# A change to a kernel

A Trainium2 kernel in raw Bass. Each change is traced through the code before it is run; then its result is given, and at the end why.

## The inputs

From the reference program:

~~~python
kernel_name = 'mk_metaformer_d1_conv_nhwc256_r4_10b186'
~~~

The reference program's inputs, by name, type and shape:

~~~text
x: float32 [32, 16, 16, 64]
L0_conv_w_q: float32 [1, 1, 64, 256]
L0_conv_w_k: float32 [1, 1, 64, 256]
L0_conv_w_v: float32 [1, 1, 64, 256]
L0_conv_w_local: float32 [3, 3, 256, 256]
L0_conv_b_local: float32 [256]
L0_conv_w_out: float32 [1, 1, 256, 64]
L0_conv_b_out: float32 [64]
L0_ffn_Wg: float32 [64, 8]
L0_ffn_bg: float32 [8]
L0_ffn_W1: float32 [8, 64, 256]
L0_ffn_b1: float32 [8, 256]
L0_ffn_W2: float32 [8, 256, 64]
L0_ffn_b2: float32 [8, 64]
~~~

## The kernel

This version passes the check below. Parts that the changes do not touch are left out, as marked.

~~~python
import itertools
import numpy as np
import concourse.bass as bass
from concourse import mybir
from contextlib import ExitStack
F32 = mybir.dt.float32
F16 = mybir.dt.float16
U32 = mybir.dt.uint32
ACT = mybir.ActivationFunctionType
ALU = mybir.AluOpType
AX = mybir.AxisListType
B, HI, WI, C = 32, 16, 16, 64
HEADS, DK, WSZ = 8, 32, 8
HC = HEADS * DK
E, HID = 8, 256
P = 128
WT = WSZ * WSZ
NT = B * HI * WI // P
TG = 4
NG = NT // TG
GT = TG * P
IG = GT // (HI * WI)
PAIRS = HEADS // 2
# ... lines 24 to 26 left out
KH = HID // P
BT = 2 * TG
CLS = E * (E - 1) // 2
# ... lines 30 to 43 stand in the diff
XS = 16.0
WS = 16.0
def at(g, per, extra):
# ... lines 47 to 57 left out
def wait(eng, sem, value):
    if value > 0:
        eng.wait_ge(sem, value)
# ... lines 61 to 64 left out
QT = NT // 4
LOADS = (0, QT // 2, QT, 2 * QT, 3 * QT, NT)
LAST = NG + 3
# ... lines 68 to 73 stand in the diff
              index=(13, 13), classes=(13, 14), tanh=15, ranks=15, ranks_out=15, weights=16, place=17,
              send=(18, 19, 20, 21, 22, 23, 24, 25))
PLANS = {b: STEADY for b in range(3)}
PLANS[3] = dict(STEADY, send=(18, 19, 20, 20, 21, 21, 22, 22))
PLANS[4] = dict(STEADY, top=(12, 12), index=(12, 12), classes=(13, 13), tanh=14, ranks=14, ranks_out=14, weights=15, place=15,
# ... lines 79 to 93 stand in the diff
def tiles_of(b):
    return range(TG * BATCH[b][0], TG * (BATCH[b][0] + BATCH[b][1]))
def program(nc, x, w_q, w_k, w_v, w_local, b_local, w_out, b_out, wg, bg, w1, b2, w2b1, cst, cst16, rows_hbm, out):
    ctx = ExitStack()
    with ctx:
        def sb(name, shape, dt=F32):
            return ctx.enter_context(nc.sbuf_tensor(name, shape, dt))
        def sem(name):
            return ctx.enter_context(nc.semaphore(name))
        ident = sb("ident", [P, P])
# ... lines 104 to 107 left out
        cst_sb = sb("cst_sb", [P, 6, CLS])
        seq16 = sb("seq16", [P, 2, P], F16)
        ones32 = sb("ones32", [P, CLS])
# ... lines 111 to 130 left out
        wrec = sb("wrec", [P, E, REC])
        wg_sb = sb("wg_sb", [P, E])
        wg_hl = sb("wg_hl", [P, 2, E], F16)
        x_sb = sb("x_sb", [P, NT, C])
        rowb = sb("rowb", [P, NT, ROW])
        st = sb("st", [P, NT, 6])
        mean = sb("mean", [P, NT])
        rstd = sb("rstd", [P, NT])
# ... lines 139 to 145 left out
        bd = sb("bd", [P, 2, TG * 2, 2, WT])
        bt = sb("bt", [P, 2, TG * 2, P])
        aa = sb("aa", [P, 2, PAIRS, GT])
        sc = sb("sc", [P, 2, HEADS, WT])
        pe_ = sb("pe_", [P, 2, HEADS, WT])
        pn = sb("pn", [P, 2, HEADS * WT])
        pt = sb("pt", [P, 2, PAIRS, P])
# ... lines 153 to 156 left out
        ys = sb("ys", [P, 2, GT])
        cv32 = ys[:].rearrange("p b t -> p (b t)")[0:C, 0:TAPS * C]
# ... lines 159 to 164 stand in the diff
        gx = sb("gx", [P, 2, BT, 2, E])
        xs2 = sb("xs2", [P, BT * P], F16)
        lg = sb("lg", [P, BT, E])
        top = sb("top", [P, BT, 8])
# ... lines 169 to 173 left out
        cid = sb("cid", [P, 3, BT])
        oh = sb("oh", [P, BT + 1, CLS], F16)
        rk = sb("rk", [P, BT + 1, CLS])
        pr_ = sb("pr_", [P, BT, CLS])
# ... lines 178 to 188 stand in the diff
        w1s = wl[:, 0:E * HID].rearrange("p (e n) -> p e n", e=E)
        b2s = wl[:, E * HID:E * (HID + C)].rearrange("p (e c) -> p e c", e=E)
        rec16 = wrec[:].bitcast(F16)
        row16 = rowb[:].bitcast(F16)
        x1 = rowb[:, :, C:2 * C]
        def records(flat, first, count):
# ... lines 195 to 208 stand in the diff
        wqk_in = sem("wqk_in")
        wv_in = sem("wv_in")
# ... lines 211 to 276 left out
        stats2_ready = sem("stats2_ready")
        ln2_step = sem("ln2_step")
        ln2_ready = sem("ln2_ready")
# ... lines 280 to 285 left out
        route_step = sem("route_step")
        gap_ready = sem("gap_ready")
        tanh_ready = sem("tanh_ready")
        weights_ready = sem("weights_ready")
        class_ready = sem("class_ready")
# ... lines 291 to 301 stand in the diff
        row_in = [sem(f"row_in{i}") for i in range(SLOTS)]
        xt3_done = sem("xt3_done")
        xt3_ready = sem("xt3_ready")
        wcur_ready = sem("wcur_ready")
        hid_done = sem("hid_done")
        gelu_ready = sem("gelu_ready")
        ffn2_done = sem("ffn2_done")
        comb_step = sem("comb_step")
        comb_ready = sem("comb_ready")
        stored = [sem(f"stored{i}") for i in range(LANES)]
# ... lines 312 to 326 left out
        xtb = [banks[2], banks[3]]
        outb = [banks[4], banks[7]]
        vlb = [banks[4], banks[3], banks[4]]
        vltb = [banks[3], banks[4], banks[3]]
# ... lines 331 to 340 stand in the diff
                skip_runtime_bounds_check_because="the table is written on the chip from counts that lie in this range")
            return values
        @block.sync
        def _(sp):
            def load_x(k):
                tiles = slice(LOADS[k], LOADS[k + 1])
                sp.dma_start(x_sb[:, tiles, :], x_tiles[:, tiles, :]).then_inc(x_in[k], 16)
            sp.dma_start(wq_sb[:], w_q[0, 0]).then_inc(wqk_in, 16)
            sp.dma_start(wk_sb[:], w_k[0, 0]).then_inc(wqk_in, 16)
            load_x(0)
            sp.dma_start(wv_sb[:], w_v[0, 0]).then_inc(wv_in, 16)
            load_x(1)
            sp.dma_start(rows[0:2, :], b_local.rearrange("(k n) -> k n", n=P)).then_inc(rows_in, 16)
            for k in range(2):
                sp.dma_start(rows[2:3, k * C:(k + 1) * C], b_out.unsqueeze(0)).then_inc(rows_in, 16)
            for k in range(2):
                sp.dma_start(wloc[:, k], w_local.rearrange("a b i o -> i (a b) o")[k * P:(k + 1) * P]).then_inc(wloc_in, 16)
            for k in range(2, len(LOADS) - 1):
                load_x(k)
            sp.dma_start(bg_sb[:], bg.unsqueeze(0).broadcast_to([P, E])).then_inc(ffn_in, 16)
            for h in range(2):
                sp.dma_start(wg_sb[h * C:(h + 1) * C, :], wg).then_inc(ffn_in, 16)
            sp.dma_start(wrec[:, :, R_W2:R_B2], w2b1).then_inc(ffn_in, 16)
            sp.wait_ge(cv_ready, 2)
            sp.dma_start(cv[C:P], cv[0:C]).then_inc(cv_in, 16)
            for h in range(2):
                sp.dma_start(w1s[h * C:(h + 1) * C], w1.rearrange("e c n -> c e n")).then_inc(w1_in, 16)
# ... lines 368 to 388 stand in the diff
            nc.gpsimd.memset(ones32[:], 1.0).then_inc(ident_ready, 1)
            pool.wait_ge(pool_step, 1)
            nc.gpsimd.affine_select(out=ident[:], in_=ident[:], compare_op=ALU.not_equal, fill=1.0, base=0,
                                    pattern=[[-1, P]], channel_multiplier=1).then_inc(ident_ready, 1)
            pool.wait_ge(ident_ready, 2)
            nc.gpsimd.tensor_copy(ident16[:], ident[:]).then_inc(ident_ready, 1)
# ... lines 395 to 398 left out
            for k in range(2):
                rows_k = slice(k * C, (k + 1) * C)
                pool.wait_ge(ident_ready, 5 + k)
                nc.gpsimd.tensor_copy(both16[rows_k], ident16[rows_k, rows_k].unsqueeze(1).broadcast_to([C, 2, C])).then_inc(ident_ready, 1)
            pool.wait_ge(ident_ready, 7)
            nc.gpsimd.memset(xsp[:], 0.0).then_inc(zeroed, 1)
            nc.gpsimd.memset(bd[:], 0.0).then_inc(zeroed, 1)
            nc.gpsimd.memset(half_pow[:], -0.5).then_inc(rows_set, 1)
            nc.gpsimd.memset(zrow[:, 0:2 * C + 2], 0.0).then_inc(rows_set, 1)
            nc.gpsimd.iota(zrow[:, 2 * C + 2:ROW].bitcast(U32), [[0, 2]], base=NOROW, channel_multiplier=0).then_inc(rows_set, 1)
            nc.gpsimd.iota(rowb[:, :, 2 * C + 2:ROW].bitcast(U32), [[P, NT], [0, 2]], base=0, channel_multiplier=1).then_inc(rows_set, 1)
# ... lines 410 to 440 left out
            def token_norm(b, part):
                n = TG * BATCH[b][1]
                lo, hi = tiles_of(b)[0], tiles_of(b)[-1] + 1
                me, qe, mo, qo = (st[:, lo:hi, k] for k in (1, 2, 4, 5))
                m, a, v, r = (vp[:, k, 0:n] for k in range(4))
                if part == 0:
                    wait(pool, stats2_ready, groups(b)[-1] + 1)
                    if b == 0:
                        pool.wait_ge(rows_set, 4)
                    link(nc.gpsimd.tensor_tensor(a, me, mo, ALU.subtract))
                    link(nc.gpsimd.tensor_tensor(v, qe, qo, ALU.add))
                    link(nc.gpsimd.tensor_tensor(m, me, mo, ALU.add))
                    linked()
                    link(nc.gpsimd.tensor_tensor(a, a, a, ALU.mult))
                    linked()
                    link(nc.gpsimd.tensor_scalar(a, a, C / 4.0, C * EPS_T, ALU.mult, ALU.add))
                if part == 1:
                    linked()
                    link(nc.gpsimd.tensor_tensor(v, v, a, ALU.add))
                    linked()
                    link(nc.gpsimd.tensor_tensor(r, v, half_pow[:, 0:n], ALU.pow))
                    linked()
                    link(nc.gpsimd.tensor_tensor(a, r, r, ALU.mult))
                    linked()
                    link(nc.gpsimd.tensor_tensor(a, a, v, ALU.mult))
                if part == 2:
                    linked()
                    link(nc.gpsimd.tensor_scalar(a, a, -0.5 * XS * C ** 0.5, 1.5 * XS * C ** 0.5, ALU.mult, ALU.add))
                    link(nc.gpsimd.tensor_scalar(m, m, -0.5, 0.0, ALU.mult, ALU.add))
                    linked()
# ... lines 471 to 476 stand in the diff
                nc.gpsimd.tensor_tensor(row16[:, tiles, C:2 * C], xn2[:, g % 2], row16[:, tiles, 0:C],
                                        ALU.subtract).then_inc(norm2_ready, 1)
            def send(b, k):
                t = tiles_of(b)[k]
                if k == 0:
                    wait(pool, pos_ready, b + 1)
                    wait(pool, weights_ready, b + 1)
                    wait(pool, norm2_ready, groups(b)[-1] + 1)
                    if b == 0:
# ... lines 486 to 497 stand in the diff
                    for b, k in due("send", g, u):
                        send(b, k)
                    t, v = tile(g, u)
                    if real(t):
# ... lines 502 to 505 left out
                        for k in range(2):
                            ins = nc.gpsimd.tensor_tensor(
                                pn[:, v % 2, :].rearrange("p (a y k c) -> p a k y c", a=PAIRS, k=2, c=WSZ)[:, :, k],
                                pe_[:, v % 2].rearrange("p (a k) (y c) -> p a k y c", k=2, c=WSZ)[:, :, k],
                                rs[:, v % 2, k::2].unsqueeze(2).unsqueeze(3).broadcast_to([P, PAIRS, WSZ, WSZ]), ALU.mult)
                        ins.then_inc(pn_ready, 1)
                        if real(nn):
                            normalise(nn, u)
# ... lines 514 to 523 stand in the diff
            for k in range(LANES):
                pool.wait_ge(stored[k], 16 * len(range(k, BLOCKS, LANES)))
        @block.scalar
        def _(act):
            act.dma_start(wo_h[:], w_out[0, 0].rearrange("(h d) o -> d h o", d=DK)).then_inc(wout_in, 16)
            act.dma_start(wo_sb[:], w_out[0, 0].rearrange("(k i) o -> i k o", i=P)).then_inc(wout_in, 16)
            act.dma_start(cst_sb[:], cst).then_inc(cst_in, 16)
            act.dma_start(seq16[:], cst16).then_inc(cst_in, 16)
            act.wait_ge(wT_done, 1)
            nc.scalar.copy(wqT[:], banks[0][0:DK, :].rearrange("p (h c) -> p h c", h=HEADS)
                           .unsqueeze(2).broadcast_to([DK, HEADS, 2, C])).then_inc(qk_ready, 1)
            act.wait_ge(wT_done, 2)
            nc.scalar.copy(wvTh[:], banks[2][0:DK, :].rearrange("p (h c) -> p h c", h=HEADS)).then_inc(v_ready, 1)
            nc.scalar.copy(wvT[:], banks[3][:, 0:2 * C].rearrange("p (k c) -> p k c", k=2)).then_inc(v_ready, 1)
            act.wait_ge(sq_in, 1)
            nc.scalar.sqrt(vb[:, 0:QT // 2], va[:, 0:QT // 2]).then_inc(sq_done, 1)
            def token_halves(b, k):
                tiles = tiles_of(b)
                wait(act, ln2_ready, b + 1)
                for t in tiles[2 * k:2 * k + 2]:
# ... lines 544 to 546 left out
                    ins = nc.scalar.activation(row16[:, t, 0:C], x1[:, t], ACT.Identity, scale=rstd[:, t:t + 1], bias=nm[:, t:t + 1])
                    if b < LATE:
                        ins = nc.scalar.activation(xn2[:, g % 2, t % TG], x1[:, t], ACT.Identity, scale=rstd[:, t:t + 1],
                                                   bias=nm[:, t:t + 1])
                    if t % TG == TG - 1:
                        ins.then_inc(high2_ready, 1)
# ... lines 553 to 557 left out
            def gate_out(b):
# ... lines 559 to 698 left out
        def _(dve):
# ... lines 700 to 704 left out
            rn = [0]
            def rstep(ins):
                rn[0] += 1
                ins.then_inc(route_step, 1)
                return rn[0]
            def rlink(ins):
                dve.wait_ge(route_step, rstep(ins))
            def variance(eps, lo, hi):
                me, qe, mo, qo = (st[:, lo:hi, k] for k in (1, 2, 4, 5))
# ... lines 714 to 749 left out
            def normalise(g, src, hb):
                b = g % 2
                for v in range(TG):
                    ins = nc.vector.tensor_scalar(xn[:, b, v], src[:, idx(g, TG, v), :], mean[:, bass.ds(idx(g, TG, v), 1)],
# ... lines 754 to 767 left out
            def top_two(b, k):
                wait(dve, lg_ready, b + 1)
                for v in range(k * TG, (k + 1) * TG):
                    ins = nc.vector.max(top[:, v], lg[:, v])
                rstep(ins)
            def top_index(b, k):
                dve.wait_ge(route_step, rn[0])
                for v in range(k * TG, (k + 1) * TG):
                    ins = nc.vector.max_index(topi[:, v], top[:, v], lg[:, v])
                rstep(ins)
            def classes(b, part):
                n = TG * BATCH[b][1]
                one, two = (first2[:, k, 0:n] for k in range(2))
                low, high = (pair[:, k, 0:n] for k in range(2))
# ... lines 782 to 790 left out
                if part == 1:
                    dve.wait_ge(route_step, rn[0])
# ... lines 793 to 795 left out
                    nc.vector.scalar_tensor_tensor(signed, tied, 2.0, fall, ALU.mult, ALU.subtract).then_inc(gap_ready, 1)
# ... lines 797 to 803 left out
                    nc.vector.tensor_tensor(oh[:, 0:n], c2.unsqueeze(2).broadcast_to([P, n, CLS]),
                                            cst_sb[:, 0].unsqueeze(1).broadcast_to([P, n, CLS]), ALU.is_equal).then_inc(class_ready, 1)
            def weights(b):
# ... lines 807 to 810 left out
                nc.vector.tensor_scalar(rowb[:, tiles, 2 * C + 1], th[:, 0:n], -0.5, 0.5, ALU.mult, ALU.add).then_inc(weights_ready, 1)
            def positions(b):
# ... lines 813 to 815 left out
                if b == 0:
                    rstep(nc.vector.tensor_copy(cnt[:], cst_sb[:, 1]))
                dve.wait_ge(route_step, rn[0])
                rlink(nc.vector.tensor_tensor(pr_[:, 0:n], rk[:, 0:n], cnt[:].unsqueeze(1).broadcast_to([P, n, CLS]), ALU.add))
                rstep(nc.vector.tensor_tensor(cnt[:], cnt[:], rk[:, n], ALU.add))
# ... lines 821 to 826 stand in the diff
                    g = t // TG
                    if t % TG == 0:
                        wait(dve, norm2_ready, g - 1)
                    rstep(nc.vector.tensor_scalar(xn2[:, g % 2, t % TG], x1[:, t], rstd[:, t:t + 1], nm[:, t:t + 1], ALU.mult, ALU.add))
            def low_half(g):
                tiles = slice(g * TG, (g + 1) * TG)
                dve.wait_ge(route_step, rn[0])
                wait(dve, norm2_ready, g)
# ... lines 835 to 840 stand in the diff
                    split_g()
                    dve.wait_ge(wvo_done, 1)
                    nc.vector.tensor_scalar(wvo[:], banks[0][:, 0:PAIRS * C].rearrange("p (a c) -> p a c", a=PAIRS),
                                            WS, None, ALU.mult).then_inc(wvo_ready, 1)
                if is_step(g, 3):
# ... lines 846 to 848 left out
                    nc.vector.tensor_tensor(wg_hl[:, 1], wg_sb[:], wg_hl[:, 0], ALU.subtract).then_inc(gatew_ready, 1)
                    nc.vector.memset(oh[:, BT], 0.0).then_inc(gatew_ready, 1)
                for u in range(TG):
                    t, v = tile(g, u)
                    if real(t):
                        src = dots[v % 2][:].rearrange("p (h j) -> p h j", h=HEADS)
                        wait(dve, dots_done, at(t, TG, v + 1))
                        nc.vector.tensor_reduce(mx[:, v % 2], src, axis=AX.X, op=ALU.max).then_inc(mx_ready, 1)
                        wait(dve, mx_ready, at(t, TG, v + 1))
                        wait(dve, exp_ready, at(t, TG, v - 1))
                        nc.vector.tensor_tensor(sc[:, v % 2], src, mx[:, v % 2].unsqueeze(2).broadcast_to([P, HEADS, WT]),
                                                ALU.subtract).then_inc(sub_ready, 1)
                    t, v = tile(g, u - 1)
                    if real(t):
                        wait(dve, exp_ready, at(t, TG, v + 1))
                        nc.vector.reduce_sum(sm[:, v % 2], pe_[:, v % 2], axis=AX.X).then_inc(sum_ready, 1)
# ... lines 865 to 877 left out
                    if u == 2 and real(prv2):
# ... lines 879 to 881 left out
                        xs = x_sb[:, bass.ds(idx(prv2, TG), TG), :]
# ... lines 883 to 887 left out
                        for v in range(TG):
                            ins = nc.vector.bn_stats(st[:, idx(prv2, TG, v), :], x1[:, idx(prv2, TG, v), :])
# ... lines 890 to 904 left out
                    if is_step(g, -1) and u == 3:
                        dve.wait_ge(cols_done, 1)
                        nc.vector.tensor_copy(cols[:], banks[1][:, 0:3]).then_inc(cols_ready, 1)
                    if is_step(g, 0) and u == 3:
# ... lines 909 to 912 left out
                        nc.vector.tensor_tensor(cv[0:C, :, 1, :], cvt, cv[0:C, :, 0, :], ALU.subtract).then_inc(cv_ready, 1)
                    if is_step(g, 3):
                        dve.wait_ge(w1_high, u + 1)
                        nc.vector.scalar_tensor_tensor(rec16[:, 2 * u:2 * u + 2, HID:2 * HID], w1s[:, 2 * u:2 * u + 2], WS,
                                                       rec16[:, 2 * u:2 * u + 2, 0:HID], ALU.mult, ALU.subtract).then_inc(w1_ready, 1)
                        if u == 3:
                            dve.wait_ge(w1_high, 5)
                            low = rec16[32:C, :, 2 * R_B2:2 * REC]
                            nc.vector.tensor_tensor(low, b2s[32:C], low, ALU.subtract).then_inc(w1_ready, 1)
# ... lines 922 to 929 left out
                    if is_step(g, 2) and u == 0:
                        dve.wait_ge(stats1_ready, NT)
                        variance(EPS_C, QT, NT)
# ... lines 933 to 938 stand in the diff
                            for k in parts(b, "low", g, u):
                                low_half(groups(b)[k])
                        for k in parts(b, "logits", g, u):
# ... lines 942 to 946 left out
                        for k in parts(b, "classes", g, u):
                            classes(b, k)
                        for k in parts(b, "weights", g, u):
# ... lines 950 to 993 stand in the diff
                row = xr[:, j % SLOTS]
                wait(dve, ffn2_done, j + 1)
                wait(dve, stored[j % LANES], 16 * (j // LANES))
                nc.vector.scalar_tensor_tensor(ob[:, j % LANES], outb[j % 2][:, 0:C], row[:, 2 * C:2 * C + 1], row[:, C:2 * C],
                                               ALU.mult, ALU.add).then_inc(comb_step, 1)
# ... lines 999 to 1012 stand in the diff
        def _(pe):
            pe.wait_ge(ident_ready, 2)
            pe.wait_ge(wqk_in, 32)
            for bank, w in ((banks[0], wq_sb), (banks[1], wk_sb), (banks[2], wv_sb)):
# ... lines 1017 to 1073 left out
            def do_a(nxt, pr):
                b = nxt % 2
                bank = turn[a_turn[pr]]
# ... lines 1077 to 1121 left out
            def body(g):
                nxt, prv, prv2 = sh(g, 1), sh(g, -1), sh(g, -2)
                for u in range(TG):
# ... lines 1125 to 1237 left out
                                         start=True, stop=True).then_inc(xt_done, 1)
                    for b, k in due("turned", g, u):
# ... lines 1240 to 1245 stand in the diff
            steps(body, -1, LAST)
            pe.wait_ge(rank_ready, NB)
            def rows_t(j):
                wait(pe, row_in[j % SLOTS], 16 * (j // SLOTS + 1))
                wait(pe, xt3_ready, j - 1)
# ... lines 1251 to 1257 stand in the diff
                    for h in range(2):
                        w1c = weights_of(j)[:, x, 0:R_W2].bitcast(F16)[:, h * HID + k * P:h * HID + (k + 1) * P]
                        last = nc.tensor.matmul(hidb[j % 2][x][:, k * P:(k + 1) * P], w1c, xtt[:, j % 3], start=(h == 0), stop=(h == 1))
                    if k == 1:
                        last.then_inc(hid_done, 1)
# ... lines 1263 to 1269 stand in the diff
                    x, k = q // 2, q % 2
                    wait(pe, gelu_ready, 4 * j + q + 1)
                    last = nc.tensor.matmul(o[:, x * C:(x + 1) * C], hh[:, j % 2, q], weights_of(j)[:, x, R_W2 + k * C:R_W2 + (k + 1) * C],
                                            start=False, stop=(k == 1), skip_group_check=True)
                last.then_inc(ffn2_done, 1)
            rows_t(0)
            rows_t(1)
            for j in range(BLOCKS + 1):
                if j < BLOCKS:
                    ffn1(j)
                if j + 2 < BLOCKS:
                    rows_t(j + 2)
# ... lines 1282 to 1289 stand in the diff
    import concourse.bacc as bacc
    from concourse.bass_utils import run_bass_kernel_spmd
# ... lines 1292 to 1299 left out
    lo, hi = np.triu_indices(E, 1)
# ... lines 1301 to 1313 left out
    args.append(nc.dram_tensor("rows_hbm", ((CLS + 1) * CAP, ROW), F32, kind="Internal").ap())
# ... lines 1315 to 1318 left out
~~~

## The check

Each version is built for the chip and then run in the instruction-level simulator with its race detector on. The run must end, and the outputs must be finite and agree with the reference within bounds. A version can fail by a data race, a semaphore race, a deadlock, NaN or inf, wrong values, a read of memory that it has not written, or a refusal by the build. The simulator fills memory that was never written with NaN and refuses most reads of bytes that still belong to an earlier tile.

## Change 1, to the kernel above

~~~diff
--- before.py
+++ after.py
@@ -30,14 +30,14 @@
 CAP = NT * P
 DYN = NT - 1
 BLOCKS = CLS + DYN
-NOROW = 1 << 24
+NOROW = NT * P
 ROW = 2 * C + 4
 R_W2 = KH * P
 R_B1 = R_W2 + KH * C
 R_B2 = R_B1 + KH
 REC = R_B2 + C // 2
-SLOTS = 12
-LANES = 4
+SLOTS = 22
+LANES = 16
 GANG = 4
 EPS_C, EPS_T = 1e-6, 1e-5
 SCALE = DK ** -0.5
@@ -68,6 +68,7 @@
 BATCH = [(2 * b, 2) for b in range(NG // 2)]
 NB = len(BATCH)
 LATE = NG // 2 - 3
+SHARED = NG // 2 - 2
 def stats_slot(b):
     return 4 * (BATCH[b][0] + BATCH[b][1] + 1) + 2
 STEADY = dict(norm=(1, 2, 3), halves=(4, 5, 6, 7), low=(6, 8), turned=9, xs=10, gate=10, gate_out=11, logits=11, top=(12, 12),
@@ -79,15 +80,24 @@
                 send=(16, 16, 17, 17, 18, 18, 18, 18))
 PLANS[5] = dict(norm=(2, 2, 3), halves=(4, 4, 5, 5), low=(5, 6), turned=7, xs=7, gate=8, gate_out=8, logits=9, top=(10, 10),
                 index=(10, 10), classes=(10, 10), tanh=12, ranks=12, ranks_out=12, weights=13, place=13, send=(18,) * 8)
-PLANS[6] = dict(norm=(2, 2, 2), halves=(6, 6, 7, 7), low=(7, 8), turned=9, xs=9, gate=10, gate_out=10, logits=10, top=(11, 11),
+PLANS[6] = dict(norm=(1, 4), power=2, halves=(6, 6, 7, 7), low=(7, 8), turned=9, xs=9, gate=10, gate_out=10, logits=10, top=(11, 11),
                 index=(11, 11), classes=(11, 11), tanh=12, ranks=12, ranks_out=12, weights=13, place=13, send=(14,) * 8)
-PLANS[7] = dict(norm=(1, 1, 1), halves=(2, 2, 3, 3), low=(3, 4), turned=4, xs=5, gate=5, gate_out=5, logits=5, top=(6, 6),
+PLANS[7] = dict(norm=(0, 1), power=1, halves=(2, 2, 3, 3), low=(3, 4), turned=4, xs=5, gate=5, gate_out=5, logits=5, top=(6, 6),
                 index=(6, 6), classes=(6, 6), tanh=7, ranks=7, ranks_out=7, weights=7, place=7, send=(8,) * 8)
 def parts(b, step, g, u):
-    slots = PLANS[b][step]
+    slots = PLANS[b].get(step, ())
     return [k for k, slot in enumerate(slots if isinstance(slots, tuple) else (slots,)) if stats_slot(b) + slot == 4 * g + u]
 def due(step, g, u):
     return [(b, k) for b in range(NB) for k in parts(b, step, g, u)]
+EARLY = 5
+FIRST = TG * (BATCH[EARLY][0] + BATCH[EARLY][1]) - CLS
+REST = DYN - FIRST
+def full_of(j):
+    if j < FIRST:
+        return j
+    return j - CLS if j >= FIRST + CLS else None
+def block_of(d):
+    return d if d < FIRST else d + CLS
 PAIR_OF = list(itertools.combinations(range(E), 2))
 def groups(b):
     return range(BATCH[b][0], BATCH[b][0] + BATCH[b][1])
@@ -159,6 +169,7 @@
         tmp = sb("tmp", [P, 2, TG, C])
         g32 = tmp[:].rearrange("p b t c -> p (b t c)")
         vp = sb("vp", [P, 4, BT])
+        vs = sb("vs", [P, 4, BT])
         nm = sb("nm", [P, NT])
         half_pow = sb("half_pow", [P, BT])
         xn2 = sb("xn2", [P, 2, TG, C])
@@ -178,11 +189,15 @@
         cnt = sb("cnt", [P, CLS])
         pos = sb("pos", [P, BT])
         posu = sb("posu", [P, NT], U32)
-        tbl = sb("tbl", [P, 8, CLS])
+        tbl = sb("tbl", [P, 9, CLS])
+        took = sb("took", [P, CLS])
+        full = sb("full", [P, CLS])
+        past = sb("past", [P, CLS], U32)
+        oidx = sb("oidx", [P, CLS], U32)
         tblu = sb("tblu", [P, 2, CLS], U32)
         tcol = sb("tcol", [P, 4])
         tb = sb("tb", [P, 8])
-        tbu = sb("tbu", [3, DYN + 1], U32)
+        tbu = sb("tbu", [3, DYN], U32)
         zrow = sb("zrow", [P, ROW])
         lastu = sb("lastu", [1, CLS], U32)
         wl = wloc[:].rearrange("p k t o -> p (k t o)")
@@ -195,14 +210,16 @@
             return [flat[:, first + k * 2 * REC:first + (k + 1) * 2 * REC].rearrange("p (x r) -> p x r", x=2) for k in range(count)]
         zf = zs[:].rearrange("p b t a c -> p (b t a c)")
         xr = zf[:, 0:SLOTS * ROW].rearrange("p (s r) -> p s r", s=SLOTS)
-        ob0 = SLOTS * ROW
-        ob = zf[:, ob0:ob0 + LANES * C].rearrange("p (s c) -> p s c", s=LANES)
-        xt0 = ob0 + LANES * C
+        xt0 = SLOTS * ROW
         xtt = zf[:, xt0:xt0 + 3 * C].bitcast(F16).rearrange("p (s n) -> p s n", s=3)
+        ob = bt[:].rearrange("p b t j -> p (b t j)")[:, 0:LANES * C].rearrange("p (s c) -> p s c", s=LANES)
         af = aa[:].rearrange("p b a t -> p (b a t)")
         hh = af[:, 0:2 * 4 * P].rearrange("p (s q n) -> p s q n", s=2, q=4)
-        wcur = (records(x_sb[:].rearrange("p t c -> p (t c)"), 0, 4) + records(zf, xt0 + 3 * C, 2) + records(af, 2 * 4 * P, 3)
-                + records(bd[:].rearrange("p b t k j -> p (b t k j)"), 0, 2) + records(rowb[:].rearrange("p t r -> p (t r)"), 0, 10))
+        wcur = (records(x_sb[:].rearrange("p t c -> p (t c)"), 0, 4) + records(wl, 0, 5) + records(af, 2 * 4 * P, 3)
+                + records(bd[:].rearrange("p b t k j -> p (b t k j)"), 0, 2)
+                + [records(t[:].rearrange("p b h j -> p (b h j)"), 0, 1)[0] for t in (sc, pe_, pt)]
+                + records(pn[:].rearrange("p b n -> p (b n)"), 0, 1)
+                + records(rowb[:].rearrange("p t r -> p (t r)"), 0, 10))
         RING = len(wcur)
         SENT_FROM = RING - 10
         banks = [ctx.enter_context(nc.psum_tensor(f"bank{i}", [P, 512], F32)) for i in range(8)]
@@ -291,11 +308,14 @@
         rank_done = sem("rank_done")
         rank_ready = sem("rank_ready")
         pos_ready = sem("pos_ready")
-        sent = sem("sent")
+        sent = [sem("sent_early"), sem("sent_late")]
         rows_set = sem("rows_set")
         filled = sem("filled")
         last_ready = sem("last_ready")
         tb_ready = sem("tb_ready")
+        power_in = sem("power_in")
+        power_out = sem("power_out")
+        masked = sem("masked")
         gate_out_ready = sem("gate_out_ready")
         tb_done = sem("tb_done")
         table_ready = sem("table_ready")
@@ -331,10 +351,10 @@
         def half(bank):
             return bank[:, 0:256].bitcast(F16)
         def weights_of(j):
-            if j < CLS:
-                lo, hi = PAIR_OF[j]
+            if full_of(j) is None:
+                lo, hi = PAIR_OF[j - FIRST]
                 return wrec[:, lo:hi + 1:hi - lo]
-            return wcur[(j - CLS) % RING]
+            return wcur[full_of(j) % RING]
         def values_of(eng, words, most):
             _, values = nc.values_load_multi_w_load_instructions(
                 words, engines=[eng.engine], min_val=0, max_val=most,
@@ -368,21 +388,25 @@
             sp.dma_start(b2s, b2).then_inc(w1_in, 16)
             sp.wait_ge(rows_set, 4)
             sp.dma_start(rows_hbm.rearrange("(k n) r -> n k r", n=CAP)[0:P], zrow[:].unsqueeze(1).broadcast_to([P, CLS + 1, ROW])).then_inc(filled, 16)
-            sp.wait_ge(sent, 16 * NT)
             for j in range(BLOCKS):
-                d = j - CLS
+                d, k = full_of(j), j - FIRST
                 if j == 0:
+                    sp.wait_ge(table_ready, 1)
+                    sp.wait_ge(sent[0], 16 * (FIRST + CLS))
+                if k == 0:
                     sp.wait_ge(last_ready, 1)
-                if d == 0:
-                    sp.wait_ge(table_ready, 1)
-                if d < 0 and j % GANG == 0:
-                    starts = values_of(sp, lastu[0:1, j:j + GANG], CLS * CAP - P)
-                if d >= 0 and d % GANG == 0:
-                    starts = values_of(sp, tbu[2:3, d:min(d + GANG, DYN)], CLS * CAP)
+                    sp.wait_ge(sent[1], 16 * (NT - FIRST - CLS))
+                if d == FIRST:
+                    sp.wait_ge(table_ready, 2)
+                if d is None and k % GANG == 0:
+                    starts = values_of(sp, lastu[0:1, k:k + GANG], CLS * CAP - P)
+                if d is not None and (d - FIRST * (d >= FIRST)) % GANG == 0:
+                    starts = values_of(sp, tbu[2:3, d:min(d + GANG, FIRST if d < FIRST else DYN)], CLS * CAP)
                 if j >= SLOTS:
                     i = j - SLOTS
                     sp.wait_ge(stored[i % LANES], 16 * (i // LANES + 1))
-                sp.dma_start(xr[:, j % SLOTS], rows_hbm[bass.ds(starts[j % GANG], P), :]).then_inc(row_in[j % SLOTS], 16)
+                start = starts[(d if d is not None and d < FIRST else k if d is None else d - FIRST) % GANG]
+                sp.dma_start(xr[:, j % SLOTS], rows_hbm[bass.ds(start, P), :]).then_inc(row_in[j % SLOTS], 16)
         @block.gpsimd
         def _(pool):
             nc.gpsimd.memset(ident[:], 0.0).then_inc(pool_step, 1)
@@ -471,6 +495,10 @@
                     link(nc.gpsimd.tensor_tensor(rstd[:, lo:hi], r, a, ALU.mult))
                     linked()
                     nc.gpsimd.tensor_tensor(nm[:, lo:hi], m, rstd[:, lo:hi], ALU.mult).then_inc(ln2_ready, 1)
+            def power(b):
+                n = TG * BATCH[b][1]
+                pool.wait_ge(power_in, b - SHARED + 1)
+                nc.gpsimd.tensor_tensor(vs[:, 3, 0:n], vs[:, 2, 0:n], half_pow[:, 0:n], ALU.pow).then_inc(power_out, 1)
             def low_half(g):
                 tiles = slice(g * TG, (g + 1) * TG)
                 wait(pool, high2_ready, g + 1)
@@ -486,12 +514,15 @@
                         pool.wait_ge(filled, 16)
                 nc.gpsimd.indirect_dma_start(out=rows_hbm, out_offset=bass.IndirectOffsetOnAxis(ap=posu[:, t:t + 1], axis=0),
                                              in_=rowb[:, t], in_offset=None, bounds_check=CLS * CAP - 1,
-                                             oob_is_err=False).then_inc(sent, 16)
+                                             oob_is_err=False).then_inc(sent[int(b > EARLY)], 16)
             def body(g):
                 nn = sh(g, 2)
                 for u in range(TG):
                     for b, k in due("norm", g, u):
-                        token_norm(b, k)
+                        if b < SHARED:
+                            token_norm(b, k)
+                    for b, k in due("power", g, u):
+                        power(b)
                     for b, k in due("low", g, u):
                         if b < LATE:
                             low_half(groups(b)[k])
@@ -514,10 +545,12 @@
             steps(body, 0, LAST)
             for j in range(BLOCKS):
                 wait(pool, comb_ready, j + 1)
-                if j == CLS:
-                    for k in range(LANES):
-                        pool.wait_ge(stored[k], 16 * len(range(k, CLS, LANES)))
-                idx_j = xr[:, j % SLOTS, 2 * C + 2:2 * C + 3].bitcast(U32)
+                if full_of(j) is None:
+                    k = j - FIRST
+                    pool.wait_ge(masked, k + 1)
+                    idx_j = oidx[:, k:k + 1]
+                else:
+                    idx_j = xr[:, j % SLOTS, 2 * C + 2:2 * C + 3].bitcast(U32)
                 nc.gpsimd.indirect_dma_start(out=out, out_offset=bass.IndirectOffsetOnAxis(ap=idx_j, axis=0),
                                              in_=ob[:, j % LANES], in_offset=None, bounds_check=NT * P - 1,
                                              oob_is_err=False).then_inc(stored[j % LANES], 16)
@@ -821,6 +854,29 @@
                 rlink(nc.vector.tensor_tensor(pr_[:, 0:n], pr_[:, 0:n], oh[:, 0:n], ALU.mult))
                 rlink(nc.vector.reduce_sum(pos[:, 0:n], pr_[:, 0:n], axis=AX.X))
                 nc.vector.tensor_copy(posu[:, tiles], pos[:, 0:n]).then_inc(pos_ready, 1)
+            def token_norm(b, part):
+                n = TG * BATCH[b][1]
+                lo, hi = tiles_of(b)[0], tiles_of(b)[-1] + 1
+                me, qe, mo, qo = (st[:, lo:hi, k] for k in (1, 2, 4, 5))
+                m, a, v, r = (vs[:, k, 0:n] for k in range(4))
+                if part == 0:
+                    wait(dve, stats2_ready, groups(b)[-1] + 1)
+                    rstep(nc.vector.tensor_tensor(a, me, mo, ALU.subtract))
+                    rstep(nc.vector.tensor_tensor(v, qe, qo, ALU.add))
+                    rstep(nc.vector.tensor_tensor(m, me, mo, ALU.add))
+                    dve.wait_ge(route_step, rn[0] - 2)
+                    rlink(nc.vector.tensor_tensor(a, a, a, ALU.mult))
+                    rlink(nc.vector.tensor_scalar(a, a, C / 4.0, C * EPS_T, ALU.mult, ALU.add))
+                    nc.vector.tensor_tensor(v, v, a, ALU.add).then_inc(power_in, 1)
+                if part == 1:
+                    wait(dve, power_out, b - SHARED + 1)
+                    wait(dve, ln2_ready, b)
+                    rlink(nc.vector.tensor_tensor(a, r, r, ALU.mult))
+                    rlink(nc.vector.tensor_tensor(a, a, v, ALU.mult))
+                    rstep(nc.vector.tensor_scalar(a, a, -0.5 * XS * C ** 0.5, 1.5 * XS * C ** 0.5, ALU.mult, ALU.add))
+                    rlink(nc.vector.tensor_scalar(m, m, -0.5, 0.0, ALU.mult, ALU.add))
+                    rlink(nc.vector.tensor_tensor(rstd[:, lo:hi], r, a, ALU.mult))
+                    nc.vector.tensor_tensor(nm[:, lo:hi], m, rstd[:, lo:hi], ALU.mult).then_inc(ln2_ready, 1)
             def plain_halves(b, k):
                 wait(dve, ln2_ready, b + 1)
                 for t in tiles_of(b)[2 * k:2 * k + 2]:
@@ -835,6 +891,53 @@
                 wait(dve, high2_ready, g + 1)
                 nc.vector.tensor_tensor(row16[:, tiles, C:2 * C], xn2[:, g % 2], row16[:, tiles, 0:C],
                                         ALU.subtract).then_inc(norm2_ready, 1)
+            base, k0 = cst_sb[:, 1], cst_sb[:, 5]
+            jcol = cst_sb[:, 4, 0:1]
+            def last_blocks():
+                dve.wait_ge(route_step, rn[0])
+                nc.vector.scalar_tensor_tensor(lastu[:], cnt[0:1], float(-P), base[0:1], ALU.add, ALU.max).then_inc(last_ready, 1)
+            def full_blocks(part):
+                rstep(nc.vector.tensor_copy(tbl[:, 0:2], cst_sb[:, 2:4]))
+                rlink(nc.vector.tensor_tensor(tbl[:, 3], cnt[:], base, ALU.subtract))
+                rlink(nc.vector.tensor_scalar(tblu[:, 0], tbl[:, 3], float(P - 1), float(P), ALU.add, ALU.max))
+                rlink(nc.vector.tensor_scalar(tblu[:, 1], tblu[:, 0], 7, None, ALU.logical_shift_right))
+                rlink(nc.vector.tensor_scalar(full[:], tblu[:, 1], 1.0, None, ALU.subtract))
+                if part == 0:
+                    rstep(nc.vector.memset(tbl[:, 2], 0.0))
+                    f = full[:]
+                else:
+                    rstep(nc.vector.tensor_copy(tbl[:, 2], took[:]))
+                    rlink(nc.vector.tensor_tensor(tbl[:, 8], full[:], took[:], ALU.subtract))
+                    f = tbl[:, 8]
+                rlink(nc.vector.tensor_tensor_scan(tbl[:, 4], ones32[:], f, 0.0, ALU.mult, ALU.add))
+                rlink(nc.vector.tensor_scalar(tbl[:, 5], tbl[:, 4], jcol, None, ALU.is_le))
+                rstep(nc.vector.reduce_sum(tcol[:, 0:1], tbl[:, 5], axis=AX.X))
+                rlink(nc.vector.tensor_tensor(tbl[:, 6], tbl[:, 5], f, ALU.mult))
+                rstep(nc.vector.reduce_sum(tcol[:, 1:2], tbl[:, 6], axis=AX.X))
+                rlink(nc.vector.tensor_scalar(tbl[:, 7], k0, tcol[:, 0:1], None, ALU.is_equal))
+                rlink(nc.vector.tensor_tensor(tbl[:, 5:8], tbl[:, 0:3], tbl[:, 7:8].broadcast_to([P, 3, CLS]), ALU.mult))
+                rstep(nc.vector.reduce_sum(tb[:, 0:3], tbl[:, 5:8], axis=AX.X))
+                rlink(nc.vector.tensor_tensor(tcol[:, 2:3], jcol, tcol[:, 1:2], ALU.subtract))
+                rstep(nc.vector.tensor_tensor(tcol[:, 2:3], tcol[:, 2:3], tb[:, 2:3], ALU.add))
+                rlink(nc.vector.tensor_scalar(tcol[:, 3:4], tcol[:, 0:1], float(CLS), float(P), ALU.is_lt, ALU.mult))
+                rlink(nc.vector.tensor_tensor(tcol[:, 3:4], tcol[:, 3:4], tcol[:, 2:3], ALU.mult))
+                rlink(nc.vector.scalar_tensor_tensor(tb[:, 2:3], tcol[:, 0:1], float(CAP), tcol[:, 3:4], ALU.mult, ALU.add))
+                nc.vector.memset(tb[:, 3:4], 0.0).then_inc(tb_ready, 1)
+                if part == 0:
+                    rlink(nc.vector.tensor_tensor(took[:], full[:], tbl[:, 4], ALU.subtract))
+                    rlink(nc.vector.tensor_scalar(took[:], took[:], float(FIRST), 0.0, ALU.add, ALU.max))
+                    rlink(nc.vector.tensor_tensor(took[:], took[:], full[:], ALU.min))
+                else:
+                    rstep(nc.vector.tensor_scalar(tbl[:, 4], full[:], float(P), float(P), ALU.mult, ALU.add))
+                    rlink(nc.vector.tensor_scalar(tbl[:, 5], full[:], 0.0, None, ALU.is_gt))
+                    rlink(nc.vector.tensor_tensor(tbl[:, 4], tbl[:, 4], tbl[:, 3], ALU.subtract))
+                    rlink(nc.vector.tensor_tensor(tbl[:, 4], tbl[:, 4], tbl[:, 5], ALU.mult))
+                    rlink(nc.vector.tensor_scalar(past[:], tbl[:, 4], jcol, float(NOROW), ALU.is_gt, ALU.mult))
+            def read_table(part):
+                dve.wait_ge(tb_done, part + 1)
+                bank, first, n = (banks[5], 0, FIRST) if part == 0 else (outb[1], 2 * P, REST)
+                nc.vector.tensor_copy(tbu[:, part * FIRST:part * FIRST + n], bank[0:3, first:first + n]).then_inc(table_ready, 1)
+                dve.wait_ge(table_ready, part + 1)
             def body(g):
                 nxt, prv2, nn = sh(g, 1), sh(g, -2), sh(g, 2)
                 if is_step(g, -1):
@@ -933,6 +1036,9 @@
                     if is_step(g, 2) and u == 2:
                         rsqrt(3, QT, NT)
                     for b in range(NB):
+                        if b >= SHARED:
+                            for k in parts(b, "norm", g, u):
+                                token_norm(b, k)
                         if b >= LATE:
                             for k in parts(b, "halves", g, u):
                                 plain_halves(b, k)
@@ -950,44 +1056,33 @@
                             weights(b)
                         for k in parts(b, "place", g, u):
                             positions(b)
+                        if b == SHARED + 1 and parts(b, "norm", g, u) == [0]:
+                            full_blocks(0)
+                        if b == SHARED and parts(b, "logits", g, u):
+                            read_table(0)
                     if u == 3 and real(nn) and g < 0:
                         normalise(nn, x_sb, 0)
                     if is_step(g, -1) and u == 3:
                         rsqrt(2, QT // 2, QT)
             steps(body, -2, LAST)
-            base, k0 = cst_sb[:, 1], cst_sb[:, 5]
-            jcol = cst_sb[:, 4, 0:1]
-            nc.vector.scalar_tensor_tensor(lastu[:], cnt[0:1], float(-P), base[0:1], ALU.add, ALU.max).then_inc(last_ready, 1)
-            rstep(nc.vector.tensor_copy(tbl[:, 0:2], cst_sb[:, 2:4]))
-            rlink(nc.vector.tensor_tensor(tbl[:, 2], cnt[:], base, ALU.subtract))
-            rlink(nc.vector.tensor_scalar(tblu[:, 0], tbl[:, 2], float(P - 1), float(P), ALU.add, ALU.max))
-            rlink(nc.vector.tensor_scalar(tblu[:, 1], tblu[:, 0], 7, None, ALU.logical_shift_right))
-            rlink(nc.vector.tensor_scalar(tbl[:, 3], tblu[:, 1], 1.0, None, ALU.subtract))
-            rlink(nc.vector.tensor_tensor_scan(tbl[:, 4], ones32[:], tbl[:, 3], 0.0, ALU.mult, ALU.add))
-            rlink(nc.vector.tensor_scalar(tbl[:, 5], tbl[:, 4], jcol, None, ALU.is_le))
-            rstep(nc.vector.reduce_sum(tcol[:, 0:1], tbl[:, 5], axis=AX.X))
-            rlink(nc.vector.tensor_tensor(tbl[:, 6], tbl[:, 5], tbl[:, 3], ALU.mult))
-            rstep(nc.vector.reduce_sum(tcol[:, 1:2], tbl[:, 6], axis=AX.X))
-            rlink(nc.vector.tensor_scalar(tbl[:, 7], k0, tcol[:, 0:1], None, ALU.is_equal))
-            rstep(nc.vector.tensor_tensor(tcol[:, 2:3], jcol, tcol[:, 1:2], ALU.subtract))
-            rlink(nc.vector.tensor_tensor(tbl[:, 4:6], tbl[:, 0:2], tbl[:, 7:8].broadcast_to([P, 2, CLS]), ALU.mult))
-            rstep(nc.vector.reduce_sum(tb[:, 0:2], tbl[:, 4:6], axis=AX.X))
-            rlink(nc.vector.tensor_scalar(tcol[:, 3:4], tcol[:, 0:1], float(CLS), float(P), ALU.is_lt, ALU.mult))
-            rlink(nc.vector.tensor_tensor(tcol[:, 3:4], tcol[:, 3:4], tcol[:, 2:3], ALU.mult))
-            rlink(nc.vector.scalar_tensor_tensor(tb[:, 2:3], tcol[:, 0:1], float(CAP), tcol[:, 3:4], ALU.mult, ALU.add))
-            nc.vector.memset(tb[:, 3:4], 0.0).then_inc(tb_ready, 1)
+            last_blocks()
+            full_blocks(1)
             dve.wait_ge(w1_ready, TG + 1)
             dve.wait_ge(att_done, NG)
             experts = [None, None]
             def take_weights(d, x):
                 if x == 0:
-                    if d % GANG == 0:
-                        experts[0], experts[1] = (values_of(dve, tbu[k:k + 1, d:min(d + GANG, DYN)], E - 1) for k in range(2))
+                    since = d - FIRST if d >= FIRST else d
+                    if since % GANG == 0:
+                        end = min(d + GANG, FIRST if d < FIRST else DYN)
+                        experts[0], experts[1] = (values_of(dve, tbu[k:k + 1, d:end], E - 1) for k in range(2))
                     if d >= RING:
-                        dve.wait_ge(ffn2_done, CLS + d - RING + 1)
+                        dve.wait_ge(ffn2_done, block_of(d - RING) + 1)
                     if d == SENT_FROM:
-                        dve.wait_ge(sent, 16 * NT)
-                ins = nc.vector.tensor_copy(wcur[d % RING][:, x:x + 1], wrec[:, bass.ds(experts[x][d % GANG], 1)])
+                        dve.wait_ge(sent[0], 16 * (FIRST + CLS))
+                        dve.wait_ge(sent[1], 16 * (NT - FIRST - CLS))
+                since = d - FIRST if d >= FIRST else d
+                ins = nc.vector.tensor_copy(wcur[d % RING][:, x:x + 1], wrec[:, bass.ds(experts[x][since % GANG], 1)])
                 if x == 1:
                     ins.then_inc(wcur_ready, 1)
             def combine(j):
@@ -999,14 +1094,24 @@
                 dve.wait_ge(comb_step, j + 1)
                 nc.vector.scalar_tensor_tensor(ob[:, j % LANES], outb[j % 2][:, C:2 * C], row[:, 2 * C + 1:2 * C + 2], ob[:, j % LANES],
                                                ALU.mult, ALU.add).then_inc(comb_ready, 1)
+            def mask(k):
+                j = FIRST + k
+                dve.wait_ge(row_in[j % SLOTS], 16 * (j // SLOTS + 1))
+                nc.vector.scalar_tensor_tensor(oidx[:, k:k + 1], xr[:, j % SLOTS, 2 * C + 2:2 * C + 3].bitcast(U32), 2 * NOROW - 1,
+                                               past[:, k:k + 1], ALU.bitwise_and, ALU.bitwise_or).then_inc(masked, 1)
             taken = 0
+            while taken < 8:
+                take_weights(taken // 2, taken % 2)
+                taken += 1
             for j in range(BLOCKS):
                 combine(j)
                 if j == 0:
-                    dve.wait_ge(tb_done, 1)
-                    nc.vector.tensor_copy(tbu[:], outb[1][0:3, 4 * P - DYN - 1:4 * P]).then_inc(table_ready, 1)
-                    dve.wait_ge(table_ready, 1)
-                while taken < 2 * DYN and taken * BLOCKS < (j + 3) * 2 * DYN:
+                    read_table(1)
+                    dve.wait_ge(route_step, rn[0])
+                if full_of(j) is None:
+                    mask(j - FIRST)
+                ahead = 2 * (j + 5) if j < FIRST - 4 else 2 * FIRST + (j - FIRST + 5) * 5 // 4
+                while taken < 2 * DYN and taken < ahead:
                     take_weights(taken // 2, taken % 2)
                     taken += 1
         @block.tensor
@@ -1240,6 +1345,9 @@
                         second_xt(b, g)
                     for b, k in due("gate", g, u):
                         gate_logits(b, g, u)
+                        if b == SHARED:
+                            pe.wait_ge(tb_ready, 1)
+                            nc.tensor.transpose(banks[5][0:3, 0:FIRST], tb[0:FIRST, 0:3], ident[0:FIRST, 0:FIRST]).then_inc(tb_done, 1)
                     for b, k in due("ranks", g, u):
                         if b > 3:
                             ranks(b, g)
@@ -1251,7 +1359,10 @@
                 nc.tensor.transpose(half(xtb[j % 2])[:, 0:P], xr[:, j % SLOTS, 0:C].bitcast(F16), ident16[:]).then_inc(xt3_done, 1)
             def ffn1(j):
                 wait(pe, xt3_ready, j + 1)
-                wait(pe, wcur_ready, j - CLS + 1)
+                if full_of(j) is not None:
+                    pe.wait_ge(wcur_ready, full_of(j) + 1)
+                if j == 0:
+                    pe.wait_ge(table_ready, 1)
                 wait(pe, gelu_ready, 4 * (j - 1))
                 for q in range(4):
                     x, k = q // 2, q % 2
@@ -1263,7 +1374,7 @@
             def ffn2(j):
                 wait(pe, comb_ready, j - 1)
                 if j == 1:
-                    pe.wait_ge(table_ready, 1)
+                    pe.wait_ge(table_ready, 2)
                 o = outb[j % 2][:, 0:2 * C]
                 nc.tensor.matmul(o, seq16[:, 1], weights_of(j)[:, :, R_B2:REC].bitcast(F16), start=True, stop=False, skip_group_check=True)
                 for q in range(4):
@@ -1282,8 +1393,8 @@
                 if j > 0:
                     ffn2(j - 1)
                 if j == 1:
-                    pe.wait_ge(tb_ready, 1)
-                    nc.tensor.transpose(outb[1][0:3, 4 * P - DYN - 1:4 * P], tb[0:DYN + 1, 0:3], ident[0:DYN + 1, 0:DYN + 1]).then_inc(tb_done, 1)
+                    pe.wait_ge(tb_ready, 2)
+                    nc.tensor.transpose(outb[1][0:3, 2 * P:2 * P + REST], tb[0:REST, 0:3], ident[0:REST, 0:REST]).then_inc(tb_done, 1)
 _INS = ['x', 'L0_conv_w_q', 'L0_conv_w_k', 'L0_conv_w_v', 'L0_conv_w_local', 'L0_conv_b_local', 'L0_conv_w_out',
         'L0_conv_b_out', 'L0_ffn_Wg', 'L0_ffn_bg', 'L0_ffn_W1']
 def kernel(**inputs):
~~~

### Trace

1. Hunks in order.
- Constants: `NOROW` becomes 8192, `SLOTS` 22, `LANES` 16, `SHARED` 6.
- Plans 6 and 7 get two-part `norm` and a `power` slot. `EARLY`=5, `FIRST`=20 and `REST`=43 are added, with `full_of` and `block_of`.
- Buffers: `vs`, `took`, `full`, `past` and `oidx` are new, `tbl` has nine rows, `tbu` is [3,63].
- `ob` moves to `bt`; `wcur` is relaid over `x_sb`, `wl`, `af`, `bd`, `sc`, `pe_`, `pt`, `pn`, `rowb`.
- Semaphores: `sent` is split; `power_in`, `power_out` and `masked` are new.
- SP: block order and waits change. Pool: `power`, and output indices from `oidx`.
- DVE: `token_norm`, two table passes, `mask`, new prefetch.
- PE: early transpose into `banks[5]`, late one into `outb[1]` at column 256, and new `table_ready` waits.

2. Sizes. NT=64, CLS=28, DYN=63, BLOCKS=91. REC=386+32=418, so a record pair is 836 words. `x_sb` has 4096 words for 4 (3344). `af` has 4096 for 1024+2508. `bd` has 2048 for 1672. `sc`, `pe_`, `pn`, `pt` have 1024 each for 836. `rowb` has 8448 for 8360. `bt` has 2048 for 16*64=1024. `zf` now needs 2904+192=3096, under the 3704 used before. `wl` needs 4180; its allocation is left out, but `b_local` has 2*P=256 values, suggesting 256 output channels. With nine taps that is 2*9*256=4608, which fits. RING=28, SENT_FROM=18. Net new tiles are under 1 KiB per partition.

3. Is `cnt` the count of exactly batches 0 to 5 at the early table? `stats_slot(5)`=54 and place 13 give slot 67. `full_blocks(0)` runs for b=7, norm part 0, at slot 70. `positions(6)` runs at 62+13=75. So 48 tiles are counted. The number of full blocks is at least 48-28=20, so all 20 early entries are real. SP waits `sent[0]` for 16*48, which covers every row below those counts. The late 16 tiles write positions past them.

4. Table arithmetic. `full` is ceil(n/128)-1, at least 0. `took` is clamp(full - inclusive sum + 20, 0, full), the part of each class taken early. In part 1, `f` = final full minus `took`, and the start adds `took` through `tb[:, 2:3]`. At most 63 full blocks exist, so 43 late entries suffice. Is `tbl[:, 5:8]` written from `tbl[:, 7:8]` harmful? Rows 5 and 6 are written first and row 7 elementwise last, each value read before its own write; `tensor_tensor` on fp32 runs at 1×, one element at a time. Each dependent read follows an `rlink`, and the `rstep`s between them do not touch its operands.

5. DVE reading its own results: the Trainium skill's VectorE page says the drain does not make such a read safe. In `token_norm` part 0, `rn[0] - 2` is the first of three steps, which is `a`; correct. The last write of `v` increments `power_in`; DVE rereads `v` only after `power_out`, which follows it. `m` is covered by earlier `rlink`s. Batch 7 overwrites `vs` at slot 70, after batch 6's part 1 at 66 and after the `ln2_ready` wait of `plain_halves(6)` at 68.

6. Can `ln2_ready` be met by mixed increments? Pool gives six; DVE waits `ln2_ready` at least b before adding its own. The order is fixed. `half_pow` was covered on Pool by `rows_set` 4 in batch 0. `power(6)` is at slot 64 with the reader at 66. `power(7)` and its reader share slot 71; none of Pool's printed work before it needs DVE's part 1 of batch 7. No cycle appears.

7. Early transpose. PE at slot 62+10=72 waits `tb_ready` 1 (DVE slot 70), writes `banks[5][0:3, 0:20]` and increments `tb_done`. DVE at slot 72 waits `tb_done` 1 and copies. Output [3,20] from `tb[0:20, 0:3]` with a 20×20 identity is legal. Does anything else use bank 5 then? The bodies of `gate_logits`, `second_xt` and `ranks` are left out, so a bank collision with a reader of gate output cannot be excluded. Attention ended by slot 70. Later PE writes, `ranks(6)` and `turned` of batch 7 at 74, take inputs produced by DVE after this copy. `ffn1(0)` waits `table_ready` 1, guarding the hidden-layer banks.

8. Late transpose: at PE j=1 after `ffn2(0)`, `outb[1]` columns 256:299. DVE reads after `combine(0)`; `ffn2(1)` waits `table_ready` 2. DVE reached `tb` again only after `tb_done` 1, so that rewrite is ordered.

9. SP loop. j=0..19 are d=0..19 in gangs of four, ending at 20. j=20 is k=0: waits `last_ready`, `sent[1]` 256. j=47 is k=27. j=48 is d=20, waits `table_ready` 2; indices are (d-20)%4; d=60 loads 60:63, three words. Is `xr` in `zs` still being read when j=0 starts? SP waits `table_ready` 1, given after DVE's stats of group 15 at slot 70, whose input needs the last attention output. The `zs` users themselves are not printed.

10. Slots and lanes. Reusing `xr` at j=22 waits `stored[0]` 16, block 0's store. `combine(16)` waits `stored[0]` 16 before overwriting `ob`. Could block i+16 supply the count? No: its combine waits for block i's store. The final Pool counts use `range(k, BLOCKS, LANES)`.

11. Prefetch. Eight half-takes precede j=0, so d=0..3 are ready. For j<16 the total is j+5 records. At j=14, d=18 is taken, waiting both `sent` sums; Pool's sends precede its output loop. At j=46 the bound is 40+38=78, so d=20 is long ready for block 48. d=48 comes at j=61 and waits `ffn2_done` 49. d=62 comes at j=84, waits `block_of(34)`+1=63, and is needed by block 90. No deadlock. Values for d=20 onward follow `read_table(1)`. The new homes are attention buffers, behind `att_done` NG; `wl` is behind `w1_ready` and the earlier `w1_high` waits.

12. Duplicate output rows. Pool no longer waits between last and full blocks. In class n, last row p repeats a full row when p < 128*full+128-n; `past` is 8192 there, and zero if full is 0. `idx | 8192` exceeds 8191 and is skipped. An empty slot holds 8192, also skipped. `2 * NOROW - 1` keeps all 14 bits. Is the immediate legal? The Trainium skill's DVE scalar page says bit-vector immediates are raw patterns and streams unconverted; both tensors are U32. Pool waits `masked` k+1 before using `oidx`, and SP's reuse of the row follows that store.

13. rows_hbm is read by SP while late sends scatter. The addresses are disjoint by step 3; sends were already unordered among themselves, so a detector at whole-tensor grain would need more than is shown.

14. Weighing: no printed line fails. The riskiest new access is the `banks[5]` transpose, closed towards the next user by `pe.wait_ge(table_ready, 1)`; next is the early read of `rows_hbm`, closed by `sp.wait_ge(sent[0], 16 * (FIRST + CLS))`. The forecast is a pass, with a data race as the main residual.

Verdict before the run: it passes the check (chance of passing: 76 in 100).

### Result

The version passed the check. It also gave the right result on a Trainium2 chip.

## Why change 1 passed

A near version failed with a semaphore race:

~~~text
SemaphoreRace: Pool (I-1576) increments semaphore 189:sent from 768 to 784 and is not ordered after SP (I-82)'s wait for it >= 768, which can be met by Pool (I-1128) (incremented it to 16), Pool (I-1142) (incremented it to 32), Pool (I-1152) (incremented it to 48), Pool (I-1164) (incremented it to 64), Pool (I-1176) (incremented it to 80), Pool (I-1183) (incremented it to 96), Pool (I-1195) (incremented it to 112), Pool (I-1215) (incremented it to 128), Pool (I-1236) (incremented it to 144), Pool (I-1250) (incremented it to 160), Pool (I-1260) (incremented it to 176), Pool (I-1272) (incremented it to 192), Pool (I-1284) (incremented it to 208), Pool (I-1291) (incremented it to 224), Pool (I- [cut]
~~~

From that version to this one:

~~~diff
--- before.py
+++ after.py
@@ -309,5 +309,5 @@
         rank_ready = sem("rank_ready")
         pos_ready = sem("pos_ready")
-        sent = sem("sent")
+        sent = [sem("sent_early"), sem("sent_late")]
         rows_set = sem("rows_set")
         filled = sem("filled")
@@ -393,8 +393,8 @@
                 if j == 0:
                     sp.wait_ge(table_ready, 1)
-                    sp.wait_ge(sent, 16 * (FIRST + CLS))
+                    sp.wait_ge(sent[0], 16 * (FIRST + CLS))
                 if k == 0:
                     sp.wait_ge(last_ready, 1)
-                    sp.wait_ge(sent, 16 * NT)
+                    sp.wait_ge(sent[1], 16 * (NT - FIRST - CLS))
                 if d == FIRST:
                     sp.wait_ge(table_ready, 2)
@@ -515,5 +515,5 @@
                 nc.gpsimd.indirect_dma_start(out=rows_hbm, out_offset=bass.IndirectOffsetOnAxis(ap=posu[:, t:t + 1], axis=0),
                                              in_=rowb[:, t], in_offset=None, bounds_check=CLS * CAP - 1,
-                                             oob_is_err=False).then_inc(sent, 16)
+                                             oob_is_err=False).then_inc(sent[int(b > EARLY)], 16)
             def body(g):
                 nn = sh(g, 2)
@@ -1080,5 +1080,6 @@
                         dve.wait_ge(ffn2_done, block_of(d - RING) + 1)
                     if d == SENT_FROM:
-                        dve.wait_ge(sent, 16 * NT)
+                        dve.wait_ge(sent[0], 16 * (FIRST + CLS))
+                        dve.wait_ge(sent[1], 16 * (NT - FIRST - CLS))
                 since = d - FIRST if d >= FIRST else d
                 ins = nc.vector.tensor_copy(wcur[d % RING][:, x:x + 1], wrec[:, bass.ds(experts[x][since % GANG], 1)])
~~~

The change lets SP begin reading `rows_hbm` once 48 of the 64 scatters have landed. FIRST is 48 - 28 = 20, so `FIRST + CLS` is 48 and the wait asks for 768.

With one semaphore `sent`, the near version stopped on that wait. The message says Pool (I-1576) takes `sent` from 768 to 784 and is not ordered after SP (I-82)'s wait for 768. No printed Pool line waits for SP or on `sent` between the sends. A 49th scatter can therefore be in flight and add counts while one of the first 48 has not fully landed.

The rule that decides it here, for these DMAs: an increment beyond the awaited value must be ordered after the wait, or after the increments that the wait counted. The Trainium skill's DMA page gives the hardware ground: DMAs in flight that share a semaphore can fill each other's count, and nothing orders DMAs across the 16 engines.

`then_inc(sent[int(b > EARLY)], 16)` closes it. Batches 0 to 5 make 48 sends, exactly 768 on `sent[0]`. Batches 6 and 7 make 16 sends, exactly 256 on `sent[1]`. Each wait asks for its semaphore's full total, so no surplus increment exists. The kernel before the change used one semaphore safely, because its waits asked for `16 * NT`, all 1024.

The rows read early are full blocks counted in `cnt` after batch 5. Later sends get positions past them.

The trace in hindsight. The forecast was right. Step 3 decided most of it: 48 tiles counted, 20 full blocks guaranteed, `sent[0]` awaited for 16*48. It did not ask why `sent` had to be split; step 6 tested mixed increments only on `ln2_ready` and step 10 only on `stored`.

Step 11 is false at "d=62 comes at j=84": at j=83 the bound is 40 + 85 = 125, so half-take 124, with its `ffn2_done` wait for 63, falls at j=83. The conclusion stands.

Step 2 guessed the size of `wloc`; steps 7 and 9 rested on left-out users of bank 5 and `zs`. The pass settles for the checker, and the chip's right result supports, that these break nothing. Step 13's whole-tensor worry did not come true.

To carry over. When a wait for all of a stream of DMAs becomes a wait for the first part of it, check whether later DMAs increment the same semaphore ordered neither after that wait nor after the increments it counts; each part then needs its own semaphore, awaited at its full total, or such an ordering.
